# A change to a kernel

A Trainium2 kernel in Tile. Each change is traced through the code before it is run; then its result is given, and at the end why.

## The inputs

From the reference program:

~~~python
kernel_name = 'mk_xattn_ffn_d1_seqx_r4_6fd75a'
~~~

The reference program's inputs, by name, type and shape:

~~~text
x: float32 [1, 2048, 256]
ctx_1024: float32 [1, 1601, 256]
mask_BxS2_bk0: bool [1, 1601]
L0_xattn_ln_x_g: float32 [256]
L0_xattn_ln_x_b: float32 [256]
L0_xattn_ln_l_g: float32 [256]
L0_xattn_ln_l_b: float32 [256]
L0_xattn_q_gamma: float32 [64]
L0_xattn_k_gamma: float32 [64]
L0_xattn_W_q: float32 [256, 256]
L0_xattn_W_kv: float32 [256, 512]
L0_xattn_W_out: float32 [256, 256]
L0_xattn_b_out: float32 [256]
L0_ffn_w1: float32 [1024, 256]
L0_ffn_conv_w: float32 [1024, 1, 3]
L0_ffn_conv_b: float32 [1024]
L0_ffn_w2: float32 [256, 1024]
~~~

## The kernel

This version passes the check below. Parts that the changes do not touch are left out, as marked.

~~~python
import math
from contextlib import ExitStack
import concourse.bass as bass
import concourse.tile as tile
from concourse import mybir
from concourse.bass import ts
from concourse.masks import make_identity
from concourse._compat import with_exitstack
F32 = mybir.dt.float32
BF16 = mybir.dt.bfloat16
I32 = mybir.dt.int32
U8 = mybir.dt.uint8
AF = mybir.ActivationFunctionType
ALU = mybir.AluOpType
AX = mybir.AxisListType
PSUM = bass.MemoryType.PSUM
P = 128
FMAX = 3.4028234663852886e38
MAGIC = 12582912.0
LN_EPS = 1e-5
LAG = 30.0
RMS_EPS = 1e-8
QUANT_EPS = 1e-5
# ... lines 24 to 46 left out
):
    nc = tc.nc
    _, NL, D = x.shape
    NX = latent_ctx.shape[1]
    DH = q_gamma.shape[0]
    H = D // DH
    NPAIR = H * DH // P
    ND = D // P
    HID = w1.shape[0]
    NH = HID // P
    NQB = NL // P
    G = 256
    QPG = G // P
    NG = NL // G
    QW = 512
    NU = NL // QW
    NSUB = QW // P
# ... lines 64 to 66 left out
    out_t = out.rearrange("o (n p) d -> p (o n) d", p=P)
    NCB = (NX + P - 1) // P
    NLB = NL // P
    NKB = NCB + NLB
    NK = NKB * P
    const = ctx.enter_context(tc.tile_pool(name="const", bufs=1))
    sm = ctx.enter_context(tc.tile_pool(name="sm", bufs=4))
    ident = const.tile([P, P], F32, name="ident")
    make_identity(nc, ident)
    ones = const.tile([P, P], F32, name="ones")
    nc.gpsimd.memset(ones, 1.0)
    ones16 = const.tile([P, P], BF16, name="ones16")
    nc.vector.memset(ones16, 1.0)
    neg_half = const.tile([P, 2 * H], F32, name="neg_half")
    nc.gpsimd.memset(neg_half, -0.5)
    def inverse_root(x, floor, op, rows, shape, gpsimd=nc.gpsimd):
        gpsimd.tensor_scalar(x, x, floor, None, op)
        e = neg_half[:rows, : shape[-1]] if len(shape) == 1 else neg_half[
            :rows, : shape[0] * shape[1]
        ].rearrange("p (a b) -> p a b", a=shape[0])
        gpsimd.tensor_tensor(x, x, e, ALU.pow)
    wo_sb = const.tile([P, ND, D], F32, name="wo_sb")
    bo_sb = const.tile([P, D], F32, name="bo_sb")
    w1T = const.tile([P, ND, HID], BF16, name="w1T")
    w2T = const.tile([P, NH, D], BF16, name="w2T")
    cw_sb = const.tile([P, NH, 3], F32, name="cw_sb")
    cb_sb = const.tile([P, NH], F32, name="cb_sb")
    w_mean = const.tile([P, 2], F32, name="w_mean")
    maskc = const.tile([P, NCB], F32, name="maskc")
    OFF = 16
    xq_all = const.tile([P, ND, NL + 2 * OFF], BF16, name="xq_all")
    units1 = const.tile([P, NQB], F32, name="units1")
    for edge in (OFF - 1, OFF + NL):
        nc.gpsimd.memset(xq_all[:, :, edge : edge + 1], 0.0)
    q_un = [const.tile([P, NPAIR * QW], F32, name=f"q_un{g}") for g in range(NU)]
    qT = [t.rearrange("p (j q) -> p j q", j=NPAIR) for t in q_un]
    x1 = [q_un[qb // NSUB].rearrange("p (s d) -> p s d", d=D)[:, qb % NSUB, :] for qb in range(NQB)]
    NC = QW // 32
    sel = const.tile([P, NC], F32, name="sel")
# ... lines 106 to 108 left out
    second = const.tile([P, 1], F32, name="second")
# ... lines 110 to 112 left out
    att = ExitStack()
    keys = att.enter_context(tc.tile_pool(name="keys", bufs=1))
    kT = keys.tile([P, NPAIR, NK], F32, name="kT")
    v_sb = keys.tile([P, NKB, D], F32, name="v_sb")
# ... lines 117 to 119 left out
    mxp = att.enter_context(tc.tile_pool(name="mxp", bufs=1 if behind is None else 2))
    ps_1 = ctx.enter_context(tc.tile_pool(name="ps_1", bufs=1, space=PSUM))
    ps_b = att.enter_context(tc.tile_pool(name="ps_b", bufs=3, space=PSUM))
    ps_o = att.enter_context(tc.tile_pool(name="ps_o", bufs=1, space=PSUM))
    def big(name):
        return ps_b.tile([P, 2, 512], F32, tag="big", name=name)
    def bank(name, shape, dtype=F32):
        return ps_1.tile(shape, dtype, tag="bank", name=name)
    def halves(hh):
        return slice(hh * DH, (hh + 1) * DH)
    class InOrder:
        def __init__(self, engine):
            self.engine = engine
        def __getattr__(self, name):
            def call(*args, **kwargs):
                return tc.keep_in_program_order(getattr(self.engine, name)(*args, **kwargs))
            return call
    tensor, vector = InOrder(nc.tensor), InOrder(nc.vector)
    scalar, gpsimd = InOrder(nc.scalar), InOrder(nc.gpsimd)
    units = [(g, pr) for g in range(NU) for pr in range(NPAIR)]
    looked = [NCB] if behind is not None else [*range(NCB, NKB), *range(NCB)]
    NLK = len(looked)
    mxs = {}
    if behind is not None:
        lag = const.tile([P, len(units) * NKB], F32, name="lag")
    def raw_scores(u, j, st, start=True, tensor=tensor):
        g, pr = units[u]
        for hh in range(2):
            tensor.matmul(
                st[:, hh, :], kT[halves(hh), pr, ts(j, P)], qT[g][halves(hh), pr, :],
                start=start, stop=True,
            )
    def look(u, n, free=False):
        j = looked[n]
        if n == 0:
            mxs[u] = mxp.tile([P, 2, NC, NLK], F32, tag="mxs", name="mxs")
        st = big("sa")
        raw_scores(u, j, st, tensor=nc.tensor if free else tensor)
        if j < NCB:
            sg = mxp.tile([P, 2, QW], F32, tag="sg", name="sg")
            (nc.scalar if free else scalar).activation(
                sg, st, AF.Identity, bias=maskc[:, j : j + 1]
            )
            st = sg
        (nc.vector if free else vector).tensor_reduce(
            mxs[u][:, :, :, n], st.rearrange("p h (c i) -> p h c i", i=32), AX.X, ALU.max,
            apply_transpose=True,
        )
    shifts = {}
    def column_maxima(u, vector=vector):
        m1 = sm.tile([P, 2 * NC], F32, tag="m1", name="m1", bufs=2)
        vector.tensor_reduce(
            m1, mxs.pop(u).rearrange("p h c j -> p (h c) j"), AX.X, ALU.max
        )
        m4 = sm.tile([P, 4, 2 * NC], F32, tag="m4", name="m4", bufs=2)
        vector.tensor_copy(m4, m1.unsqueeze(1).to_broadcast([P, 4, 2 * NC]))
        return m4
    def transpose_maxima(m4, tensor=tensor):
        tp = bank("tpm", [P, 2, P])
        tensor.transpose(tp[:, 0, :], m4.rearrange("p a b -> p (a b)"), ident)
        return tp
    def row_maxima(tp, vector=vector):
        nm = sm.tile([P, 32], F32, tag="nm", name="nm", bufs=2)
        hi = sm.tile([P, 32], BF16, tag="hi", name="hi", bufs=2)
        for dst in (hi, nm):
            vector.tensor_reduce(
                dst, tp[:, 0, :].rearrange("p (a i) -> p i a", a=4), AX.X, ALU.max,
                negate=True,
            )
        return tp, nm, hi
    def place_maxima(u, tp, nm, hi, vector=vector):
        val = tp[:, 1, :32]
        vector.scalar_tensor_tensor(val, hi, second, nm, ALU.mult, ALU.add)
        rows = sm.tile([P, NC, 32], BF16, tag="rows", name="rows", bufs=2)
        vector.tensor_tensor(
            rows, val.unsqueeze(1).to_broadcast([P, NC, 32]),
            sel.unsqueeze(2).to_broadcast([P, NC, 32]), ALU.mult,
        )
        shifts[u] = rows.rearrange("p c i -> p (c i)")
    with tc.tile_pool(name="pro", bufs=1, side="right") as pro, tc.tile_pool(
        name="pw", bufs=2, side="right"
    ) as pw:
# ... lines 202 to 208 left out
        def load(i):
            latent, t0, nb, rows = groups[i]
            t = pw.tile([P, 4, D], F32, tag="tok", name="tok", bufs=8)
# ... lines 212 to 221 left out
        def column(name, src):
            t = pro.tile([P, ND], F32, name=name)
            nc.scalar.dma_start(t, src.rearrange("(c p) -> p c", p=P))
            return t
        def head_column(name, src):
            t = pro.tile([P, 1], F32, name=name)
            for i in range(P // DH):
                nc.scalar.dma_start(t[i * DH : (i + 1) * DH, :], src.rearrange("(d o) -> d o", o=1))
            return t
        lg, lb = column("lg", ln_l_g), column("lb", ln_l_b)
        wkv_sb = pro.tile([P, ND, 2 * D], F32, name="wkv_sb")
        nc.scalar.dma_start(wkv_sb, w_kv.rearrange("(c p) o -> p c o", p=P))
        wq_sb = pro.tile([P, ND, D], F32, name="wq_sb")
# ... lines 235 to 237 left out
        mask8c = pro.tile([P, NCB], U8, name="mask8c")
# ... lines 239 to 249 left out
        def normalize(i):
            latent, _, nb, rows = groups[i]
            t = toks[i]
            st = pw.tile([P, 4, 6], F32, tag="st", name="st")
            mv = pw.tile([P, 4, 2], F32, tag="mv", name="mv")
            rs = pw.tile([P, 4], F32, tag="rs", name="rs")
            for b in range(nb):
                nc.vector.bn_stats(st[:rows, b, :], t[:rows, b, :])
                nc.vector.bn_aggr(mv[:rows, b, :], st[:rows, b, :])
            r, v = rs[:rows, :nb], mv[:rows, :nb, 1]
            if latent:
                nc.vector.tensor_scalar(r, v, 1.0 + LN_EPS, None, ALU.mult)
                inverse_root(r, LN_EPS * LN_EPS, ALU.add, rows, (nb,))
            else:
                nc.vector.tensor_copy(r, v)
                inverse_root(r, LN_EPS, ALU.add, rows, (nb,))
            for b in range(nb):
                nc.vector.tensor_scalar(
                    t[:rows, b, :], t[:rows, b, :], mv[:rows, b, 0:1], rs[:rows, b : b + 1],
                    ALU.subtract, ALU.mult,
                )
        feats = {}
        def to_features(i):
            latent, _, nb, rows = groups[i]
            g, b_ = (lg, lb) if latent else (xg, xb)
            n = nb * rows
            t = toks.pop(i)
            feats[i] = pw.tile([P, ND, 512], F32, tag="feat", name="feat")
            tp = big("tp")
            for c in range(ND):
                for b in range(nb):
                    nc.tensor.transpose(
                        tp[:, c, b * rows : (b + 1) * rows], t[:rows, b, ts(c, P)],
                        ident[:rows, :rows],
                    )
                nc.scalar.activation(
                    feats[i][:, c, :n], tp[:, c, :n], AF.Identity,
                    bias=b_[:, c : c + 1], scale=g[:, c : c + 1],
                )
        later = []
        def head_norm(src, nb, rows, gamma, dst, then):
            raw = pw.tile([P, 2, D], F32, tag="raw", name="raw", bufs=4)
            sq = pw.tile([P, 2, D], F32, tag="sq", name="sq")
            ss = pw.tile([P, 2, H], F32, tag="ss", name="ss", bufs=4)
# ... lines 294 to 301 left out
            def finish():
                nn = pw.tile([P, 2, D], F32, tag="nn", name="nn")
# ... lines 304 to 308 left out
                tp = ps_o.tile([P, NPAIR, 2 * P], F32, tag="ot", name="tph")
# ... lines 310 to 318 left out
        def project_kv(j, nb, rows, feat, c0):
# ... lines 320 to 330 left out
            )
        def project_q(qb, feat, c0):
            qp = bank("qp", [P, 2, D])
            for b in range(2):
                for c in range(ND):
                    nc.tensor.matmul(
                        qp[:, b, :], feat[:, c, c0 + b * P : c0 + (b + 1) * P], wq_sb[:, c, :],
                        start=(c == 0), stop=(c == ND - 1),
                    )
            g, s = divmod(qb, NSUB)
            head_norm(qp, 2, P, qg, qT[g][:, :, s * P : (s + 2) * P], lambda: None)
# ... lines 342 to 352 left out
        def fetch_weights():
            for i, w in enumerate((w1, w2)):
                src = w.rearrange("(k a p) d -> p k a d", p=P, k=2)
                for k in range(2):
                    t = pro.tile([P, 4 * D], F32, name=f"w_sb{i}{k}")
                    nc.sync.dma_start(t.rearrange("p (a d) -> p a d", d=w.shape[1]), src[:, k])
                    w_parts[i].append(t)
        def weight_steps(i):
            part = pro.tile([P, 2], F32, name=f"part{i}")
            wr = pro.tile([P, 1], F32, name=f"wr{i}")
            wi = pro.tile([P, NH * D], BF16, name=f"wi{i}")
            wm = w_mean[:, i : i + 1]
            for k, f in enumerate(w_parts[i]):
                nc.vector.tensor_reduce(
                    part[:, k : k + 1], f, AX.X, ALU.add, apply_absolute_value=True
                )
            yield
            tot = bank("tot", [P, 1])
            for k in range(2):
                nc.tensor.matmul(tot, ones, part[:, k : k + 1], start=(k == 0), stop=(k == 1))
            nc.vector.tensor_scalar(wm, tot, 1.0 / (D * HID), QUANT_EPS, ALU.mult, ALU.max)
            nc.vector.reciprocal(wr, wm)
            yield
            for k, f in enumerate(w_parts[i]):
                nc.vector.tensor_scalar(f, f, wr, MAGIC, ALU.mult, ALU.add)
                nc.vector.tensor_scalar(f, f, MAGIC + 1.0, MAGIC - 1.0, ALU.min, ALU.max)
                nc.vector.tensor_scalar(wi[:, ts(k, 4 * D)], f, -MAGIC, None, ALU.add)
                yield
            w3 = wi.rearrange("p (a d) -> p a d", d=(w1, w2)[i].shape[1])
            for k in range(ND):
                for n in range(NH):
                    if i == 0:
                        nc.sync.dma_start(w1T[:, k, ts(n, P)], w3[:, n, ts(k, P)], transpose=True)
                    else:
                        nc.sync.dma_start(w2T[:, n, ts(k, P)], w3[:, k, ts(n, P)], transpose=True)
            yield
        def first_maxima():
            for n in range(NLK):
                look(0, n, free=True)
            mx = transpose_maxima(column_maxima(0, nc.vector), nc.tensor)
            place_maxima(0, *row_maxima(mx, nc.vector), nc.vector)
        weight_work = [step for i in range(2) for step in [weight_steps(i)] * 5]
        normalize(0)
        nc.vector.tensor_scalar(qg, qg, DH ** -0.5, None, ALU.mult)
        to_features(0)
        normalize(1)
# ... lines 399 to 418 left out
        for step in weight_work:
# ... lines 420 to 423 left out
    FRONT, MID, END, LATE = range(4)
    def at(k, call, when):
        plan.setdefault((k, when), []).append(call)
    def quant_scales(amax, n, vector=nc.vector):
        vector.tensor_scalar(amax, amax, QUANT_EPS, None, ALU.max)
        sc = sm.tile([P, QPG], F32, tag="qsc", name="qsc")
        vector.reciprocal(sc[:, :n], amax)
        vector.tensor_scalar(sc[:, :n], sc[:, :n], 127.0, None, ALU.mult)
        return sc
    def product_units(amax, i):
        vector.tensor_scalar(amax, amax, w_mean[:, i : i + 1], 1.0 / 127.0, ALU.mult, ALU.mult)
    def as_rows(cols, n):
        cm = sm.tile([P, QPG, P], F32, tag="cm", name="cm", bufs=2)
        for i in range(n):
            gpsimd.tensor_scalar(cm[:, i, :], ones, cols[:, i : i + 1], None, ALU.mult)
        return cm
    def repeat_rows(tp, cm):
        for i in range(QPG):
            tensor.transpose(tp[:, i, :], cm[:, i, :], ident)
    wk = ctx.enter_context(tc.tile_pool(name="wk", bufs=1, side="right"))
    ptp = ctx.enter_context(
        tc.tile_pool(name="ptp", bufs=4 if behind is None else 6, side="right")
    )
    acp = ctx.enter_context(tc.tile_pool(name="acp", bufs=2, side="right"))
    with att:
        def scores(u, j):
            st = big("st")
            rows = shifts[u]
            for hh in range(2):
                tensor.matmul(
                    st[:, hh, :], ones16[halves(hh), :], rows[halves(hh), :],
                    start=True, stop=False,
                )
            raw_scores(u, j, st, start=False)
            return st
        def exponential(u, j, st):
            pt = ptp.tile([P, 2, QW], F32, tag="pt", name="pt")
            i = u * NKB + j
            scalar.activation(
                pt, st, AF.Exp, bias=maskc[:, j : j + 1] if j < NCB else 0.0,
                accum_out=None if behind is None else lag[:, i : i + 1],
            )
            return pt
        def attend(u, j, pt, ot, first, last):
            g, pr = units[u]
            for hh in range(2):
                h = 2 * pr + hh
                tensor.matmul(
                    ot[halves(hh), :], v_sb[:, j, h * DH : (h + 1) * DH], pt[:, hh, :],
                    start=first, stop=last,
                )
        def add_dma(dst, src, first=False):
            if first:
                gpsimd.dma_start(dst, src)
            else:
                gpsimd.dma_start(dst, src, accum_op=ALU.add)
        def add_up(b, n, pt, sums):
            if n != 1:
                add_dma(sums[(b + n // 2) % 2], pt, b < 2)
        def add_up_vector(b, pt, sums):
            if b == 0:
                vector.tensor_copy(sums[2], pt)
            else:
                vector.tensor_tensor(sums[2], sums[2], pt, ALU.add)
        def finish_unit(k, sums, dst, end):
            box = {}
            acc, acd, acv = sums
            def denominators():
                box["dn"] = bank("dn", [P, QW])
                terms = [acv, acc, acd] if end else [acc]
                for n, term in enumerate(terms):
                    for hh in range(2):
                        tensor.matmul(
                            box["dn"][halves(hh), :], ones[:, :DH], term[:, hh, :],
                            start=(n == 0), stop=(n == len(terms) - 1),
                        )
            def divide():
                vector.reciprocal(box["dn"], box["dn"])
                vector.tensor_tensor(dst, dst, box["dn"], ALU.mult)
            if not end:
                at(k + 1, lambda: add_dma(acd, acv), FRONT)
                at(k + 3, lambda: add_dma(acc, acd), FRONT)
            at(k if end else k + 5, denominators, MID)
            at(k if end else k + 5, divide, END)
        def finish_block(k, qb, oT, sub):
            box = {}
            def project_out():
                box["po"] = bank("po", [P, D])
                for c in range(ND):
                    tensor.matmul(
                        box["po"], oT[:, c, ts(sub, P)], wo_sb[:, c, :],
                        start=(c == 0), stop=(c == ND - 1),
                    )
            def residual():
                vector.tensor_tensor(x1[qb], box["po"], x1[qb], ALU.add)
                st = sm.tile([P, 6], F32, tag="st3", name="st3")
                box["mv"] = sm.tile([P, 2], F32, tag="mv3", name="mv3")
                vector.bn_stats(st, x1[qb])
                vector.bn_aggr(box["mv"], st)
            def inverse_deviation():
                inverse_root(box["mv"][:, 1:2], LN_EPS, ALU.add, P, (1,), gpsimd)
            def normalize():
                box["y"] = wk.tile([P, D], F32, tag="y", name="y")
                vector.tensor_scalar(
                    box["y"], x1[qb], box["mv"][:, 0:1], box["mv"][:, 1:2], ALU.subtract, ALU.mult
                )
                vector.tensor_reduce(
                    units1[:, qb : qb + 1], box["y"], AX.X, ALU.max, apply_absolute_value=True
                )
                box["sc"] = quant_scales(units1[:, qb : qb + 1], 1, vector)
            def quantize():
                vector.tensor_scalar(box["y"], box["y"], box["sc"][:, 0:1], None, ALU.mult)
                box["yq"] = wk.tile([P, D], BF16, tag="yq", name="yq")
                vector.tensor_scalar(box["yq"], box["y"], MAGIC, -MAGIC, ALU.add, ALU.add)
            def transpose():
                t0 = OFF + qb * P
                for c in range(ND):
                    tc.keep_in_program_order(nc.sync.dma_start(
                        xq_all[:, c, t0 : t0 + P], box["yq"][:, ts(c, P)], transpose=True
                    ))
            def unit_row():
                product_units(units1[:, qb : qb + 1], 0)
                box["cm"] = as_rows(units1[:, qb : qb + 1], 1)
            def unit_spread():
                tb = bank("tpu", [P, P])
                tensor.transpose(tb, box["cm"][:, 0, :], ident)
                scalar.copy(ib_all[:, 1 + qb * P : 1 + (qb + 1) * P], tb)
            def bias():
                gpsimd.tensor_tensor(x1[qb], x1[qb], bo_sb, ALU.add)
            for n, call in (
                (-1, bias), (0, project_out), (0, residual), (1, inverse_deviation), (2, normalize),
                (2, quantize), (2, transpose), (2, unit_row), (3, unit_spread),
            ):
                at(k + n, call, MID if call is project_out else END)
        fp = att.enter_context(tc.tile_pool(name="fp", bufs=2))
        ib_all = fp.tile([P, NL + 2], F32, name="ib_all", bufs=1)
        for edge in (0, NL + 1):
            nc.gpsimd.memset(ib_all[:, edge : edge + 1], 0.0)
        NP = NH // 2
        NC2 = NH // 2
        groups_ = [{} for _ in range(NG)]
        chunk = {}
        def hidden(s):
            g, c = s // NP, s % NP * 2
            ph = big("ph")
# ... lines 569 to 575 left out
        def dequantize(s):
            t0 = s // NP * G
            h = fp.tile([P, 2, G + 2], F32, tag="h", name="h")
            vector.tensor_tensor(
                h, chunk[s].pop("ph")[:, :, : G + 2],
                ib_all[:, t0 : t0 + G + 2].unsqueeze(1).to_broadcast([P, 2, G + 2]), ALU.mult,
            )
            chunk[s]["h"] = h
        def first_taps(s):
            c = s % NP * 2
            h = chunk[s]["h"]
            pre = fp.tile([P, 2, G], F32, tag="pre", name="pre", bufs=3)
            side = fp.tile([P, 3, G], F32, tag="side", name="side")
            chunk[s].update(pre=pre, side=side)
            for j in range(2):
                scalar.activation(
                    pre[:, j, :], h[:, j, 1 : G + 1], AF.Identity,
                    bias=cb_sb[:, c + j : c + j + 1], scale=cw_sb[:, c + j, 1:2],
                )
            scalar.activation(side[:, 0, :], h[:, 0, 0:G], AF.Copy, scale=cw_sb[:, c, 0:1])
        def second_taps(s):
            c = s % NP * 2
            h, side = chunk[s]["h"], chunk[s]["side"]
            scalar.activation(side[:, 1, :], h[:, 1, 0:G], AF.Copy, scale=cw_sb[:, c + 1, 0:1])
            scalar.activation(side[:, 2, :], h[:, 1, 2 : G + 2], AF.Copy, scale=cw_sb[:, c + 1, 2:3])
        def last_tap(s):
            c = s % NP * 2
            h, pre, side = chunk[s]["h"], chunk[s]["pre"], chunk[s]["side"]
            gpsimd.tensor_tensor(side[:, 1, :], side[:, 1, :], side[:, 2, :], ALU.add)
            vector.scalar_tensor_tensor(
                pre[:, 0, :], h[:, 0, 2 : G + 2], cw_sb[:, c, 2:3], pre[:, 0, :], ALU.mult, ALU.add
            )
            gpsimd.tensor_tensor(pre, pre, side[:, 0:2, :], ALU.add)
        def silu(s):
            g, c = s // NP, s % NP * 2
            if c % NC2 == 0:
                t = fp.tile([P, G, NC2], F32, tag="t", name="t", bufs=4)
                groups_[g].setdefault("t", []).append(t)
            t = groups_[g]["t"][-1][:, :, c % NC2 : c % NC2 + 2]
            scalar.activation(t.rearrange("p t c -> p c t"), chunk.pop(s)["pre"], AF.Silu)
        def magnitudes(g, i):
            b = groups_[g]
            m = fp.tile([P, G], F32, tag="m", name="m")
            vector.tensor_reduce(m, b["t"][i], AX.X, ALU.max, apply_absolute_value=True)
            if i:
                vector.tensor_tensor(m, m, b["m"], ALU.max)
            b["m"] = m
        def columns(g):
            b = groups_[g]
            b["tp"] = bank("tpa", [P, QPG, P])
            for i in range(QPG):
                tensor.transpose(b["tp"][:, i, :], b["m"][:, ts(i, P)], ident)
        def scales(g):
            b = groups_[g]
            b["unit"] = sm.tile([P, QPG], F32, tag="am2", name="am2")
            vector.tensor_reduce(b["unit"], b.pop("tp"), AX.X, ALU.max)
            sc = quant_scales(b["unit"], QPG, vector)
            b["cm"] = as_rows(sc, QPG)
            product_units(b["unit"], 1)
        def rounding(g):
            b = groups_[g]
            tb = bank("tpb", [P, QPG, P])
            repeat_rows(tb, b.pop("cm"))
            for t in b["t"]:
                vector.tensor_tensor(
                    t, t, tb.rearrange("p i t -> p (i t)").unsqueeze(2).to_broadcast([P, G, NC2]),
                    ALU.mult,
                )
            b["hq"] = fp.tile([P, G, NH], BF16, tag="hq", name="hq", bufs=1)
            for i, t in enumerate(b["t"]):
                vector.tensor_scalar(b["hq"][:, :, ts(i, NC2)], t, MAGIC, -MAGIC, ALU.add, ALU.add)
        def product(g, i):
            b = groups_[g]
            if i == 0:
                b["py"] = big("py")[:, :QPG, :D]
            for c in range(NH):
                tensor.matmul(
                    b["py"][:, i, :], b["hq"][:, ts(i, P), c], w2T[:, c, :],
                    start=(c == 0), stop=(c == NH - 1),
                )
        def residual_out(g):
            b = groups_[g]
            for i in range(QPG):
                qb = g * QPG + i
                res = fp.tile([P, D], F32, tag="res", name="res")
                vector.scalar_tensor_tensor(
                    res, b["py"][:, i, :], b["unit"][:, i : i + 1], x1[qb], ALU.mult, ALU.add
                )
                nc.sync.dma_start(out_t[:, qb, :], res)
        def feed_forward(g, k, pace):
            for n in range(NP):
                s, t = g * NP + n, k + n * pace
                for m, call in (
                    (-1, hidden), (0, dequantize), (0, first_taps), (1, second_taps), (1, last_tap),
                    (3, silu),
                ):
                    at(t + m, lambda call=call, s=s: call(s), LATE)
                if n % 2:
                    at(t + 4, lambda n=n: magnitudes(g, n // 2), LATE)
            t = k + (NP - 1) * pace
            for m, call in (
                (5, columns), (5, scales), (6, rounding), (7, lambda g: product(g, 0)),
                (8, lambda g: product(g, 1)), (9, residual_out),
            ):
                at(t + m, lambda call=call: call(g), LATE)
        assert NKB == 29 and NCB == 13
        beats = [[NCB + i, i] for i in range(NCB)] + [list(range(2 * NCB, NKB))]
        NB = len(beats)
        AHEAD = NCB - 3 if NLK > 1 else 1
        pts = {}
        def unit_beat(k):
            u, b = divmod(k, NB)
            return (u, b, beats[b]) if u < len(units) else (u, b, [])
        for j in beats[0]:
            pts[0, j] = exponential(0, j, scores(0, j))
        for g, k in enumerate((43, 67, 75, 95, 103, 118, 126, 134)):
            feed_forward(g, k, 2)
        oT = mx = ot = sums = None
        for k in range(len(units) * NB):
            u, b, blocks = unit_beat(k)
# ... lines 696 to 698 left out
            if b == 0:
                if pr == 0:
                    oT = wk.tile([P, NPAIR, QW], F32, tag="oT", name="oT", bufs=2)
                ot = ps_o.tile([P, QW], F32, tag="ot", name="ot")
                sums = [
                    acp.tile([P, 2, QW], F32, tag=t, name=t) for t in ("acc", "acd", "acv")
                ]
            for call in plan.pop((k, FRONT), []):
                call()
            for n, j in enumerate(blocks):
                add_up(b, n, pts[u, j], sums)
            for j in following:
                pts[v, j] = exponential(v, j, scores(v, j))
            if ahead:
                for n in range(NLK):
# ... lines 714 to 719 left out
            for n, j in enumerate(blocks):
                attend(u, j, pts[u, j], ot, (b, n) == (0, 0), (b, n) == (NB - 1, 2))
            if b == NB - 1:
                vector.tensor_copy(oT[:, pr, :], ot)
            for call in plan.pop((k, END), []):
                call()
            add_up_vector(b, pts[u, blocks[1]], sums)
            for j in blocks:
                del pts[u, j]
            if ahead and b == AHEAD + 1:
                place_maxima(u + 1, *row_maxima(transpose_maxima(mx)))
            if b == NB - 1:
                finish_unit(k + 1, sums, oT[:, pr, :], not ahead)
                if pr == NPAIR - 1:
                    nc.sync.dma_start(
                        q_un[g].rearrange("p (s d) -> p s d", d=D), x_t[:, ts(g, NSUB), :]
                    )
                    for sub in range(NSUB):
                        finish_block(
                            k + 8 + 2 * sub if ahead else k + 2 + sub, g * NSUB + sub, oT, sub
                        )
            for call in plan.pop((k, LATE), []):
                call()
        while plan:
# ... lines 744 to 747 left out
    if behind is not None:
        worst = sm.tile([P, 1], F32, tag="worst", name="worst")
        nc.vector.tensor_reduce(worst, lag, AX.X, ALU.max)
        nc.vector.tensor_scalar(worst, worst, math.exp(LAG), None, ALU.is_gt)
        many = bank("many", [P, 1])
        nc.tensor.matmul(many, ones, worst, start=True, stop=True)
        nc.vector.tensor_copy(behind, many)
@with_exitstack
def kernel_body(ctx: ExitStack, tc: tile.TileContext, *args: bass.AP):
    flags = ctx.enter_context(tc.tile_pool(name="flags", bufs=1))
    behind = flags.tile([P, 1], I32, name="behind")
    layer(tc, *args, behind)
    count = tc.nc.values_load(behind[0:1, 0:1], min_val=0, max_val=P)
    with tc.If(count > 0):
        layer(tc, *args, None)
_INS = [
# ... lines 764 to 768 left out
_OUTS = [((1, 2048, 256), 'float32')]
def kernel(**inputs):
# ... lines 771 to 777 left out
    for name in _INS:
        a = _np.ascontiguousarray(inputs[name])
        arrays[f"in_{name}_dram"] = a
        args.append(nc.dram_tensor(f"in_{name}_dram", a.shape, _mybir.dt.from_np(a.dtype), kind="ExternalInput").ap())
    for i, (shape, dtype) in enumerate(_OUTS):
        dt = _mybir.dt.from_np(_np.dtype(dtype))
        args.append(nc.dram_tensor(f"out_{i}_dram", shape, dt, kind="ExternalOutput").ap())
# ... lines 785 to 790 left out
~~~

## The check

Each version is built for the chip and then run in the instruction-level simulator with its race detector on. The run must end, and the outputs must be finite and agree with the reference within bounds. A version can fail by a data race, a semaphore race, a deadlock, NaN or inf, wrong values, a read of memory that it has not written, or a refusal by the build. The simulator fills memory that was never written with NaN and refuses most reads of bytes that still belong to an earlier tile. Tile gives a tile its slot at its first write; tiles of one tag take their slots in the order in which the code first writes them, while other ready work may be reordered; a deadlock over slots is found when the kernel is built.

## Change 1, to the kernel above

~~~diff
--- before.py
+++ after.py
@@ -73,6 +73,8 @@
     sm = ctx.enter_context(tc.tile_pool(name="sm", bufs=4))
     ident = const.tile([P, P], F32, name="ident")
     make_identity(nc, ident)
+    ident16 = const.tile([P, P], BF16, name="ident16")
+    nc.vector.tensor_copy(ident16, ident)
     ones = const.tile([P, P], F32, name="ones")
     nc.gpsimd.memset(ones, 1.0)
     ones16 = const.tile([P, P], BF16, name="ones16")
@@ -141,7 +143,7 @@
     NLK = len(looked)
     mxs = {}
     if behind is not None:
-        lag = const.tile([P, len(units) * NKB], F32, name="lag")
+        near = const.tile([P, len(units)], F32, name="near")
     def raw_scores(u, j, st, start=True, tensor=tensor):
         g, pr = units[u]
         for hh in range(2):
@@ -151,10 +153,16 @@
             )
     def look(u, n, free=False):
         j = looked[n]
+        st = big("sa")
+        raw_scores(u, j, st, tensor=nc.tensor if free else tensor)
+        if behind is not None:
+            mxs[u] = mxp.tile([P, 1], F32, tag="mxs", name="mxs")
+            (nc.vector if free else vector).tensor_reduce(
+                mxs[u], st.rearrange("p h q -> p (h q)"), AX.X, ALU.max
+            )
+            return
         if n == 0:
             mxs[u] = mxp.tile([P, 2, NC, NLK], F32, tag="mxs", name="mxs")
-        st = big("sa")
-        raw_scores(u, j, st, tensor=nc.tensor if free else tensor)
         if j < NCB:
             sg = mxp.tile([P, 2, QW], F32, tag="sg", name="sg")
             (nc.scalar if free else scalar).activation(
@@ -167,6 +175,10 @@
         )
     shifts = {}
     def column_maxima(u, vector=vector):
+        if behind is not None:
+            m = sm.tile([P, P], F32, tag="m4", name="m4", bufs=2)
+            vector.tensor_copy(m, mxs.pop(u).to_broadcast([P, P]))
+            return m
         m1 = sm.tile([P, 2 * NC], F32, tag="m1", name="m1", bufs=2)
         vector.tensor_reduce(
             m1, mxs.pop(u).rearrange("p h c j -> p (h c) j"), AX.X, ALU.max
@@ -176,9 +188,15 @@
         return m4
     def transpose_maxima(m4, tensor=tensor):
         tp = bank("tpm", [P, 2, P])
-        tensor.transpose(tp[:, 0, :], m4.rearrange("p a b -> p (a b)"), ident)
+        tensor.transpose(
+            tp[:, 0, :], m4 if behind is not None else m4.rearrange("p a b -> p (a b)"), ident
+        )
         return tp
     def row_maxima(tp, vector=vector):
+        if behind is not None:
+            nm = sm.tile([P, 1], F32, tag="nm", name="nm", bufs=2)
+            vector.tensor_reduce(nm, tp[:, 0, :], AX.X, ALU.max, negate=True)
+            return tp, nm, None
         nm = sm.tile([P, 32], F32, tag="nm", name="nm", bufs=2)
         hi = sm.tile([P, 32], BF16, tag="hi", name="hi", bufs=2)
         for dst in (hi, nm):
@@ -188,6 +206,12 @@
             )
         return tp, nm, hi
     def place_maxima(u, tp, nm, hi, vector=vector):
+        if behind is not None:
+            bias = sm.tile([P, NCB + 1], F32, tag="bias", name="bias", bufs=2)
+            vector.tensor_scalar(bias[:, :NCB], maskc, nm, None, ALU.add)
+            vector.tensor_copy(bias[:, NCB:], nm)
+            shifts[u] = bias
+            return
         val = tp[:, 1, :32]
         vector.scalar_tensor_tensor(val, hi, second, nm, ALU.mult, ALU.add)
         rows = sm.tile([P, NC, 32], BF16, tag="rows", name="rows", bufs=2)
@@ -441,13 +465,14 @@
         for i in range(QPG):
             tensor.transpose(tp[:, i, :], cm[:, i, :], ident)
     wk = ctx.enter_context(tc.tile_pool(name="wk", bufs=1, side="right"))
-    ptp = ctx.enter_context(
-        tc.tile_pool(name="ptp", bufs=4 if behind is None else 6, side="right")
-    )
+    ptp = ctx.enter_context(tc.tile_pool(name="ptp", bufs=6, side="right"))
     acp = ctx.enter_context(tc.tile_pool(name="acp", bufs=2, side="right"))
     with att:
         def scores(u, j):
             st = big("st")
+            if behind is not None:
+                raw_scores(u, j, st)
+                return st
             rows = shifts[u]
             for hh in range(2):
                 tensor.matmul(
@@ -458,11 +483,12 @@
             return st
         def exponential(u, j, st):
             pt = ptp.tile([P, 2, QW], F32, tag="pt", name="pt")
-            i = u * NKB + j
-            scalar.activation(
-                pt, st, AF.Exp, bias=maskc[:, j : j + 1] if j < NCB else 0.0,
-                accum_out=None if behind is None else lag[:, i : i + 1],
-            )
+            if behind is not None:
+                i = min(j, NCB)
+                bias = shifts[u][:, i : i + 1]
+            else:
+                bias = maskc[:, j : j + 1] if j < NCB else 0.0
+            scalar.activation(pt, st, AF.Exp, bias=bias)
             return pt
         def attend(u, j, pt, ot, first, last):
             g, pr = units[u]
@@ -472,40 +498,51 @@
                     ot[halves(hh), :], v_sb[:, j, h * DH : (h + 1) * DH], pt[:, hh, :],
                     start=first, stop=last,
                 )
-        def add_dma(dst, src, first=False):
+        def add_dma(dst, src, first):
             if first:
                 gpsimd.dma_start(dst, src)
             else:
                 gpsimd.dma_start(dst, src, accum_op=ALU.add)
-        def add_up(b, n, pt, sums):
-            if n != 1:
-                add_dma(sums[(b + n // 2) % 2], pt, b < 2)
-        def add_up_vector(b, pt, sums):
-            if b == 0:
-                vector.tensor_copy(sums[2], pt)
+        def add_up(u, b, n, pt, sums):
+            acc, acd, acv = sums
+            if (n == 0 or (n == 1 and b % 2)) and (u < len(units) - 1 or b < NB - 3):
+                i = 3 * (b // 2) + b % 2 + n
+                add_dma(sums[i % 2], pt, i < 2)
+            elif b == 0 and n == 1:
+                vector.tensor_copy(acv, pt)
             else:
-                vector.tensor_tensor(sums[2], sums[2], pt, ALU.add)
-        def finish_unit(k, sums, dst, end):
+                vector.tensor_tensor(acv, acv, pt, ALU.add)
+        def finish_unit(k, u, sums, dst):
             box = {}
             acc, acd, acv = sums
+            end = u == len(units) - 1
+            def join(part):
+                vector.tensor_tensor(acv, acv, part, ALU.add)
             def denominators():
                 box["dn"] = bank("dn", [P, QW])
-                terms = [acv, acc, acd] if end else [acc]
-                for n, term in enumerate(terms):
-                    for hh in range(2):
-                        tensor.matmul(
-                            box["dn"][halves(hh), :], ones[:, :DH], term[:, hh, :],
-                            start=(n == 0), stop=(n == len(terms) - 1),
-                        )
+                for hh in range(2):
+                    tensor.matmul(
+                        box["dn"][halves(hh), :], ones[:, :DH], acv[:, hh, :],
+                        start=True, stop=True,
+                    )
             def divide():
-                vector.reciprocal(box["dn"], box["dn"])
-                vector.tensor_tensor(dst, dst, box["dn"], ALU.mult)
-            if not end:
-                at(k + 1, lambda: add_dma(acd, acv), FRONT)
-                at(k + 3, lambda: add_dma(acc, acd), FRONT)
-            at(k if end else k + 5, denominators, MID)
-            at(k if end else k + 5, divide, END)
-        def finish_block(k, qb, oT, sub):
+                r = box["r"] = wk.tile([P, QW], F32, tag="r", name="r")
+                vector.reciprocal(r, box["dn"])
+                vector.tensor_tensor(dst, dst, r, ALU.mult)
+            def compare():
+                within = wk.tile([P, QW], BF16, tag="within", name="within")
+                vector.tensor_scalar(within, box["r"], math.exp(LAG), None, ALU.is_le)
+                vector.scalar_tensor_tensor(
+                    within, box["r"], math.exp(-LAG), within, ALU.is_ge, ALU.mult
+                )
+                vector.tensor_reduce(near[:, u : u + 1], within, AX.X, ALU.min)
+            at(k - 2 if end else k + 1, lambda: join(acc), FRONT)
+            at(k - 1 if end else k + 2, lambda: join(acd), FRONT)
+            at(k if end else k + 2, denominators, MID)
+            at(k if end else k + 2, divide, END)
+            if behind is not None:
+                at(k + 5 if end else k + 3, compare, END)
+        def finish_block(k, qb, oT, sub, last):
             box = {}
             def project_out():
                 box["po"] = bank("po", [P, D])
@@ -533,14 +570,22 @@
                 box["sc"] = quant_scales(units1[:, qb : qb + 1], 1, vector)
             def quantize():
                 vector.tensor_scalar(box["y"], box["y"], box["sc"][:, 0:1], None, ALU.mult)
-                box["yq"] = wk.tile([P, D], BF16, tag="yq", name="yq")
+                box["yq"] = wk.tile([P, D], BF16, tag="yq", name="yq", bufs=2)
                 vector.tensor_scalar(box["yq"], box["y"], MAGIC, -MAGIC, ALU.add, ALU.add)
             def transpose():
                 t0 = OFF + qb * P
+                if last:
+                    tp = bank("tpy", [P, ND, P], BF16)
+                    for c in range(ND):
+                        tensor.transpose(tp[:, c, :], box["yq"][:, ts(c, P)], ident16)
+                    scalar.copy(xq_all[:, :, t0 : t0 + P], tp)
+                    return
                 for c in range(ND):
                     tc.keep_in_program_order(nc.sync.dma_start(
                         xq_all[:, c, t0 : t0 + P], box["yq"][:, ts(c, P)], transpose=True
                     ))
+            def bias():
+                gpsimd.tensor_tensor(x1[qb], x1[qb], bo_sb, ALU.add)
             def unit_row():
                 product_units(units1[:, qb : qb + 1], 0)
                 box["cm"] = as_rows(units1[:, qb : qb + 1], 1)
@@ -548,14 +593,12 @@
                 tb = bank("tpu", [P, P])
                 tensor.transpose(tb, box["cm"][:, 0, :], ident)
                 scalar.copy(ib_all[:, 1 + qb * P : 1 + (qb + 1) * P], tb)
-            def bias():
-                gpsimd.tensor_tensor(x1[qb], x1[qb], bo_sb, ALU.add)
             for n, call in (
                 (-1, bias), (0, project_out), (0, residual), (1, inverse_deviation), (2, normalize),
-                (2, quantize), (2, transpose), (2, unit_row), (3, unit_spread),
+                (2, quantize), (2, unit_row), (2, transpose), (3, unit_spread),
             ):
                 at(k + n, call, MID if call is project_out else END)
-        fp = att.enter_context(tc.tile_pool(name="fp", bufs=2))
+        fp = att.enter_context(tc.tile_pool(name="fp", bufs=1 if behind is None else 2))
         ib_all = fp.tile([P, NL + 2], F32, name="ib_all", bufs=1)
         for edge in (0, NL + 1):
             nc.gpsimd.memset(ib_all[:, edge : edge + 1], 0.0)
@@ -581,23 +624,22 @@
                 ib_all[:, t0 : t0 + G + 2].unsqueeze(1).to_broadcast([P, 2, G + 2]), ALU.mult,
             )
             chunk[s]["h"] = h
-        def first_taps(s):
+        def taps(s):
             c = s % NP * 2
             h = chunk[s]["h"]
             pre = fp.tile([P, 2, G], F32, tag="pre", name="pre", bufs=3)
             side = fp.tile([P, 3, G], F32, tag="side", name="side")
             chunk[s].update(pre=pre, side=side)
+            for n, j, tap in ((1, 1, 0), (2, 1, 2), (0, 0, 0)):
+                scalar.activation(
+                    side[:, n, :], h[:, j, tap : G + tap], AF.Copy,
+                    scale=cw_sb[:, c + j, tap : tap + 1],
+                )
             for j in range(2):
-                scalar.activation(
-                    pre[:, j, :], h[:, j, 1 : G + 1], AF.Identity,
-                    bias=cb_sb[:, c + j : c + j + 1], scale=cw_sb[:, c + j, 1:2],
-                )
-            scalar.activation(side[:, 0, :], h[:, 0, 0:G], AF.Copy, scale=cw_sb[:, c, 0:1])
-        def second_taps(s):
-            c = s % NP * 2
-            h, side = chunk[s]["h"], chunk[s]["side"]
-            scalar.activation(side[:, 1, :], h[:, 1, 0:G], AF.Copy, scale=cw_sb[:, c + 1, 0:1])
-            scalar.activation(side[:, 2, :], h[:, 1, 2 : G + 2], AF.Copy, scale=cw_sb[:, c + 1, 2:3])
+                vector.tensor_scalar(
+                    pre[:, j, :], h[:, j, 1 : G + 1], cw_sb[:, c + j, 1:2], cb_sb[:, c + j : c + j + 1],
+                    ALU.mult, ALU.add,
+                )
         def last_tap(s):
             c = s % NP * 2
             h, pre, side = chunk[s]["h"], chunk[s]["pre"], chunk[s]["side"]
@@ -609,7 +651,7 @@
         def silu(s):
             g, c = s // NP, s % NP * 2
             if c % NC2 == 0:
-                t = fp.tile([P, G, NC2], F32, tag="t", name="t", bufs=4)
+                t = fp.tile([P, G, NC2], F32, tag="t", name="t", bufs=3)
                 groups_[g].setdefault("t", []).append(t)
             t = groups_[g]["t"][-1][:, :, c % NC2 : c % NC2 + 2]
             scalar.activation(t.rearrange("p t c -> p c t"), chunk.pop(s)["pre"], AF.Silu)
@@ -632,64 +674,61 @@
             sc = quant_scales(b["unit"], QPG, vector)
             b["cm"] = as_rows(sc, QPG)
             product_units(b["unit"], 1)
-        def rounding(g):
+        def scales_spread(g):
+            tb = bank("tpb", [P, QPG, P])
+            repeat_rows(tb, groups_[g].pop("cm"))
+            groups_[g]["tb"] = fp.tile([P, G], F32, tag="tb", name="tb")
+            scalar.copy(groups_[g]["tb"], tb.rearrange("p i t -> p (i t)"))
+        def rounding(g, i):
             b = groups_[g]
-            tb = bank("tpb", [P, QPG, P])
-            repeat_rows(tb, b.pop("cm"))
-            for t in b["t"]:
-                vector.tensor_tensor(
-                    t, t, tb.rearrange("p i t -> p (i t)").unsqueeze(2).to_broadcast([P, G, NC2]),
-                    ALU.mult,
-                )
-            b["hq"] = fp.tile([P, G, NH], BF16, tag="hq", name="hq", bufs=1)
-            for i, t in enumerate(b["t"]):
-                vector.tensor_scalar(b["hq"][:, :, ts(i, NC2)], t, MAGIC, -MAGIC, ALU.add, ALU.add)
+            t = b["t"][i]
+            vector.tensor_tensor(
+                t, t, b["tb"].unsqueeze(2).to_broadcast([P, G, NC2]), ALU.mult
+            )
+            if i == 0:
+                b["hq"] = fp.tile([P, G, NH], BF16, tag="hq", name="hq", bufs=1)
+            vector.tensor_scalar(b["hq"][:, :, ts(i, NC2)], t, MAGIC, -MAGIC, ALU.add, ALU.add)
         def product(g, i):
             b = groups_[g]
-            if i == 0:
-                b["py"] = big("py")[:, :QPG, :D]
+            py = big("py")[:, 0, :D]
             for c in range(NH):
                 tensor.matmul(
-                    b["py"][:, i, :], b["hq"][:, ts(i, P), c], w2T[:, c, :],
-                    start=(c == 0), stop=(c == NH - 1),
-                )
-        def residual_out(g):
-            b = groups_[g]
-            for i in range(QPG):
-                qb = g * QPG + i
-                res = fp.tile([P, D], F32, tag="res", name="res")
-                vector.scalar_tensor_tensor(
-                    res, b["py"][:, i, :], b["unit"][:, i : i + 1], x1[qb], ALU.mult, ALU.add
-                )
-                nc.sync.dma_start(out_t[:, qb, :], res)
+                    py, b["hq"][:, ts(i, P), c], w2T[:, c, :], start=(c == 0), stop=(c == NH - 1)
+                )
+            qb = g * QPG + i
+            res = fp.tile([P, D], F32, tag="res", name="res")
+            vector.scalar_tensor_tensor(
+                res, py, b["unit"][:, i : i + 1], x1[qb], ALU.mult, ALU.add
+            )
+            nc.sync.dma_start(out_t[:, qb, :], res)
         def feed_forward(g, k, pace):
             for n in range(NP):
                 s, t = g * NP + n, k + n * pace
                 for m, call in (
-                    (-1, hidden), (0, dequantize), (0, first_taps), (1, second_taps), (1, last_tap),
-                    (3, silu),
+                    (-1, hidden), (-1, dequantize), (0, taps), (1, last_tap), (1 + pace, silu),
                 ):
                     at(t + m, lambda call=call, s=s: call(s), LATE)
                 if n % 2:
-                    at(t + 4, lambda n=n: magnitudes(g, n // 2), LATE)
-            t = k + (NP - 1) * pace
+                    at(t + 2 + pace, lambda n=n: magnitudes(g, n // 2), LATE)
+            t = k + (NP - 1) * pace + pace
             for m, call in (
-                (5, columns), (5, scales), (6, rounding), (7, lambda g: product(g, 0)),
-                (8, lambda g: product(g, 1)), (9, residual_out),
+                (3, columns), (3, scales), (4, scales_spread), (4, lambda g: rounding(g, 0)),
+                (5, lambda g: rounding(g, 1)), (6, lambda g: product(g, 0)),
+                (6, lambda g: product(g, 1)),
             ):
                 at(t + m, lambda call=call: call(g), LATE)
-        assert NKB == 29 and NCB == 13
-        beats = [[NCB + i, i] for i in range(NCB)] + [list(range(2 * NCB, NKB))]
+        blocks_ = [*range(NCB, NCB + 4), *range(NCB), *range(NCB + 4, NKB)]
+        beats = [blocks_[i : i + 3] for i in range(0, NKB, 3)]
         NB = len(beats)
-        AHEAD = NCB - 3 if NLK > 1 else 1
+        AHEAD = NB - 4 if NLK > 1 else 1
         pts = {}
         def unit_beat(k):
             u, b = divmod(k, NB)
             return (u, b, beats[b]) if u < len(units) else (u, b, [])
         for j in beats[0]:
             pts[0, j] = exponential(0, j, scores(0, j))
-        for g, k in enumerate((43, 67, 75, 95, 103, 118, 126, 134)):
-            feed_forward(g, k, 2)
+        for g, k in enumerate((29, 47, 55, 67, 75, 86, 90, 94)):
+            feed_forward(g, k, 2 if g < 5 else 1)
         oT = mx = ot = sums = None
         for k in range(len(units) * NB):
             u, b, blocks = unit_beat(k)
@@ -701,12 +740,14 @@
                     oT = wk.tile([P, NPAIR, QW], F32, tag="oT", name="oT", bufs=2)
                 ot = ps_o.tile([P, QW], F32, tag="ot", name="ot")
                 sums = [
-                    acp.tile([P, 2, QW], F32, tag=t, name=t) for t in ("acc", "acd", "acv")
+                    acp.tile([P, 2, QW], F32, tag=t[:2], name=t, bufs=b_)
+                    for t, b_ in (("acc", 3), ("acd", 3), ("vec", 2))
                 ]
+                finish_unit(k + NB, u, sums, oT[:, pr, :])
             for call in plan.pop((k, FRONT), []):
                 call()
             for n, j in enumerate(blocks):
-                add_up(b, n, pts[u, j], sums)
+                add_up(u, b, n, pts[u, j], sums)
             for j in following:
                 pts[v, j] = exponential(v, j, scores(v, j))
             if ahead:
@@ -718,25 +759,21 @@
             for call in plan.pop((k, MID), []):
                 call()
             for n, j in enumerate(blocks):
-                attend(u, j, pts[u, j], ot, (b, n) == (0, 0), (b, n) == (NB - 1, 2))
+                attend(u, j, pts.pop((u, j)), ot, (b, n) == (0, 0), (b, n) == (NB - 1, len(blocks) - 1))
             if b == NB - 1:
                 vector.tensor_copy(oT[:, pr, :], ot)
             for call in plan.pop((k, END), []):
                 call()
-            add_up_vector(b, pts[u, blocks[1]], sums)
-            for j in blocks:
-                del pts[u, j]
             if ahead and b == AHEAD + 1:
                 place_maxima(u + 1, *row_maxima(transpose_maxima(mx)))
             if b == NB - 1:
-                finish_unit(k + 1, sums, oT[:, pr, :], not ahead)
                 if pr == NPAIR - 1:
                     nc.sync.dma_start(
                         q_un[g].rearrange("p (s d) -> p s d", d=D), x_t[:, ts(g, NSUB), :]
                     )
                     for sub in range(NSUB):
                         finish_block(
-                            k + 8 + 2 * sub if ahead else k + 2 + sub, g * NSUB + sub, oT, sub
+                            k + (5 if ahead else 2) + sub, g * NSUB + sub, oT, sub, not ahead
                         )
             for call in plan.pop((k, LATE), []):
                 call()
@@ -747,8 +784,8 @@
                     call()
     if behind is not None:
         worst = sm.tile([P, 1], F32, tag="worst", name="worst")
-        nc.vector.tensor_reduce(worst, lag, AX.X, ALU.max)
-        nc.vector.tensor_scalar(worst, worst, math.exp(LAG), None, ALU.is_gt)
+        nc.vector.tensor_reduce(worst, near, AX.X, ALU.min)
+        nc.vector.tensor_scalar(worst, worst, 0.5, None, ALU.is_lt)
         many = bank("many", [P, 1])
         nc.tensor.matmul(many, ones, worst, start=True, stop=True)
         nc.vector.tensor_copy(behind, many)
~~~

### Trace

1. The diff, hunk by hunk.
- `ident16` is a new bf16 const. `lag` becomes `near`, [P, 8].
- `look`, `column_maxima`, `transpose_maxima`, `row_maxima` and `place_maxima` get a branch for `behind is not None`. Tags: mxs, m4, nm, bias.
- `ptp` has 6 slots in both passes. `scores` and `exponential` take the shift as a bias.
- `add_up` is split over DMA and vector. `finish_unit` uses joins, `r`, `within` and `near`.
- `finish_block` has a PE transpose for the last unit (bank "tpy", bf16), and `yq` has 2 slots.
- Pool `fp` becomes `bufs=1 if behind is None else 2`. `taps` merges two functions. `t` goes from 4 slots to 3.
- `scales_spread`, `rounding(g, i)` and `product` are restructured, and `tb` is a new SBUF tile.
- `feed_forward` offsets, `beats`, NB, AHEAD, group starts and paces change.
- Accumulators use `tag=t[:2]` with 3, 3 and 2 slots. The final test uses `near`.

2. Sizes. `out` is [1, 2048, 256], so NL = 2048, D = 256, NU = 4, NPAIR = 2 and there are 8 units. A weight part is [P, 4·D] and `wi` is [P, NH·D] filled by two parts, so NH = 8, NP = 4 and NC2 = 4. The new `beats` cover 29 blocks in threes: NB = 10, with two blocks in the last beat.

3. Is the shift well formed in the first pass? `mxs` is [P, 1], and `vector.tensor_copy(m, mxs.pop(u).to_broadcast([P, P]))` repeats it. The transpose puts all 128 maxima on each partition, and the negated max gives one value. `bias[:, :NCB]` and `bias[:, NCB:]` are both written before any exponential indexes `min(j, NCB)`. Two bias slots serve unit u and unit u+1. Closed.

4. Do the accumulators survive their shared tag? "acc"[:2] and "acd"[:2] are both "ac", with 3 slots. Unit 0 takes two and unit 1's acc takes the third at beat 10. Unit 1's acd is first written by `add_up` at beat 11. `join(acc)` of unit 0 sits in FRONT of beat 11, earlier in the code, so its slot is released in time. "ve" has two slots, and unit 0's `acv` ends at beat 12. Closed.

5. Are the partial sums complete? i = 3·(b//2) + b%2 + n. Beat 0 gives 0, beat 1 gives 1 and 2, beat 2 gives 3, and beat 9 gives 13 and 14. The first two are plain copies, one to acc and one to acd. The vector path starts with the copy at (0, 1) and adds (0, 2) afterwards. In the last unit DMA adds stop at b = 6. Its joins are at beats 78 and 79, and `denominators` at 80 follows every vector add. Closed.

6. Is the PE transpose legal? `yq` and `ident16` are bf16 and the output is bf16. The Trainium skill's PSUM page says that transposes write the input dtype, and that 2-byte elements land correctly in aligned even runs. Each run is 128 elements. [P, 2, 128] bf16 is 512 bytes in one bank, and ScalarE may read bf16 there. Closed.

7. Space. In the first pass acp falls by 4 KiB, fp loses 4 KiB of `t` and gains 2 KiB of `tb`, wk gains 3.5 KiB, and lag shrinks. In the fallback ptp gains 8 KiB, acp loses 4 KiB, wk gains 2.5 KiB, and fp loses about 10 KiB. Both net changes are negative.

8. Does `dequantize` still read written bytes of `ib_all`? Unit 1 ends at k = 19, and `finish_block` is placed at 24 + sub. For qb = 2 the base is 26, `transpose` is at 28 END and `unit_spread` at 29 END. Group 0 has k = 29, and `(-1, dequantize)` puts s = 0 at 28 LATE. It reads `ib_all[:, 0:258]`. Column 257 belongs to `1 + qb * P` with qb = 2 and is written a beat later in the code. Only columns 0 and NL+1 were memset. So column 257 is read before its write.
The same holds for group 1 (read at 46, spread of qb 4 at 47) and group 3 (read at 66, spread of qb 8 at 67). This is a run-time fault in the first pass, and it feeds `h[:, 0, 2 : G + 2]`.

9. Do one-slot fp tags hold in the fallback? The kernel traces `layer(tc, *args, None)` inside `tc.If`, so it is built whatever the count. There `fp` has bufs = 1, and `m = fp.tile([P, G], F32, tag="m", name="m")` names no bufs.
- `magnitudes(g, 0)` runs for n = 1. It writes m0 and keeps it as `b["m"]`.
- `magnitudes(g, 1)` runs for n = 3. First `vector.tensor_reduce(m, b["t"][i], ...)` writes m1, which needs the only slot.
- m0 still holds that slot, because the next line, `vector.tensor_tensor(m, m, b["m"], ALU.max)`, reads m0.
- That line also reads m1, so it cannot go before the reduce.

The reduce waits for the release of m0, the release waits for the max, and the max waits for the reduce. No reordering breaks this. Before the change the pool had two slots in both passes.

10. `h` in the same pool. Group 5 has pace 1 and k = 86. `dequantize(20)` is at 85, `dequantize(21)` at 86 and `last_tap(20)` at 87. With one slot, h(21) waits for the release of h(20), whose reader on `vector` is kept later in program order. This is a second cycle. At pace 2, `last_tap(s)` and `dequantize(s+1)` share beat t+1 with the tap listed first, so those groups pass this point.

11. The other fp tags. `pre` has 3 explicit slots. `side` at pace 1 has `last_tap(s)` listed before `taps(s+1)` in the same beat. `res` is read by its DMA and then released. These hold. In the first pass every default fp tag has two slots, so m0 and m1 coexist.

12. Ranking. The unwritten column of step 8 would show only when the program runs. The slot cycle of step 9 arises in group 0 of the fallback on every schedule, and a deadlock over slots is found when the kernel is built. The forecast is therefore a deadlock reported by the build over tag "m" in the `behind is None` pass, with the `h` cycle behind it and the early `ib_all` read never reached.

Verdict before the run: it deadlocks (chance of passing: 3 in 100).

### Result

The version deadlocked.

~~~text
DeadlockException: Deadlock detected!
Tile m_7727 (needed by I-7728, InstTensorReduce from kernel.py::137) is waiting for a slot of tag 'm' (without tag= or offset=, a tile's tag is its name) of pool 'fp' (bufs=1); all of that tag's slots are held by m_7587.
Tile sa_7772 (needed by I-7773, InstMatmult from kernel.py::137) is waiting for a slot of tag 'big' of pool 'ps_b' (bufs=3); all of that tag's slots are held by sa_7759, sa_7764, sa_7768.
If the tiles on a line above must be live at the same time, raise bufs= for their tag or give some of them another tag.
  line 822, in kernel: with _tile.TileContext(nc) as tc:
~~~

## Trying a fix

Step 9 found it: m_7727 is m1, m_7587 is m0, in `fp` at bufs=1. The sa tiles likely queue behind that blocked reduce. Tag `m` needs two slots. Steps 10 and 8 found two more faults; `dequantize` at offset 0 cures both.

~~~diff
--- before.py
+++ after.py
@@ -658,5 +658,5 @@
         def magnitudes(g, i):
             b = groups_[g]
-            m = fp.tile([P, G], F32, tag="m", name="m")
+            m = fp.tile([P, G], F32, tag="m", name="m", bufs=2)
             vector.tensor_reduce(m, b["t"][i], AX.X, ALU.max, apply_absolute_value=True)
             if i:
@@ -706,5 +706,5 @@
                 s, t = g * NP + n, k + n * pace
                 for m, call in (
-                    (-1, hidden), (-1, dequantize), (0, taps), (1, last_tap), (1 + pace, silu),
+                    (-1, hidden), (0, dequantize), (0, taps), (1, last_tap), (1 + pace, silu),
                 ):
                     at(t + m, lambda call=call, s=s: call(s), LATE)
~~~

m0 and m1 coexist for 1 KiB more in the fallback, inside step 7's margin. At pace 1 `last_tap(s)` now precedes `dequantize(s+1)` in its beat, and groups 0, 1 and 3 read `ib_all` at 29, 47 and 67, after those beats' END spreads. `ph` spans a beat, leaving two of three big slots, which score and look tiles use in turn. The left-out look schedule and a fault at run time remain the risks. Chance of passing: 77 in 100.

The patched version passed the check.

The run confirms that the patched version builds and passes; it was not run on a chip. The `m` hunk cures the reported cycle for 1 KiB in the fallback. The `dequantize` hunk was not tested alone, so the runs prove neither its need nor its effect; both rest on the counts of steps 8 and 10. It gives up the earlier read of `ph`, which again holds a "big" slot across a beat. By the same counts, `bufs=2` on `h` with starts one beat later for groups 0, 1 and 3 would keep that part; this was not run.

## Why change 1 failed

The deciding rule comes from the code and the message: two tiles of one tag that one instruction reads together need two slots. `vector.tensor_tensor(m, m, b["m"], ALU.max)` is such an instruction. Before the change, the pool's `bufs=2` in both passes protected it, although the tile names no `bufs` of its own.

The sa tiles in the message are likely a consequence: the `look` reductions that would free them are kept in program order on the vector engine, behind the blocked one.

On a chip. The build stops while the instructions are being ordered, so no program exists and nothing reaches a chip.

The trace in hindsight. Step 9 decided it, with the right tag, pass and instruction. The first result settles the `m` cycle and neither of the other two faults that the trace named.

Step 10's `h` cycle recounts correctly on paper but was not run by itself. The patched version does not have it: at beat 87 `last_tap(20)` is listed before `dequantize(21)`.

Step 8's early read also recounts correctly and was not reached. The patched version does not have it, since the reads at 29, 47 and 67 are LATE, after the END writes of those beats. No deciding step rested on left-out lines.

To carry over. When a pool's default `bufs` is cut to 1 in one traced branch, check each tag that names no `bufs` for a tile still to be read when the next tile of that tag is first written, as with a running maximum kept across calls. It is a cycle where that read also needs the next tile, or is kept in order behind something that waits for the next tile's slot; where nothing makes that read wait, directly or through other work, for the next tile's slot, the next write merely waits. Trace the fallback branch too, since it is built whatever the runtime count.
